# A change to a kernel

A Trainium2 kernel in raw Bass for eight cores. Each change is traced through the code before it is run; then its result is given, and at the end why.

## The inputs

From the reference program:

~~~python
kernel_name = 'mk_vit_tower_d1_tok_img4096_r4_a9e5e8'
~~~

The reference program's inputs, by name, type and shape, before any split over the cores:

~~~text
x: float32 [32, 64, 64, 2]
L0_tok_A_abslog: float32 [64, 64]
L0_tok_A_phase: float32 [64, 64]
L0_attn_Wq: float32 [1024, 4096]
L0_attn_Wk: float32 [1024, 1024]
L0_attn_Wv: float32 [1024, 1024]
L0_attn_Wo: float32 [4096, 1024]
L0_ffn_gate_w: float32 [8, 1024]
L0_ffn_base_w: float32 [1024, 1024]
L0_ffn_base_b: float32 [1024]
L0_ffn_lora_A: float32 [8, 16, 1024]
L0_ffn_lora_B: float32 [8, 1024, 16]
~~~

## The kernel

This version passes the check below. Parts that the changes do not touch are left out, as marked.

~~~python
from contextlib import ExitStack
import numpy as np
import concourse.bass as bass
from concourse import mybir
F32 = mybir.dt.float32
F16 = mybir.dt.float16
BF16 = mybir.dt.bfloat16
ALU = mybir.AluOpType
ACT = mybir.ActivationFunctionType
X = mybir.AxisListType.X
CORES = 8
P = 128
BATCH, POS, NST = 32, 64, 64
SEQS = BATCH // CORES
HID = 1024
HALF = HID // 2
TOK = SEQS * POS
TILES = TOK // P
KC = HID // P
HEADS, KVH, DH = 32, 8, 128
GRP = HEADS // KVH
H2 = GRP // 2
QW, KVW = GRP * DH, 2 * DH
GW = QW + KVW
STEPS = KVH * TILES
NE, RANK = 8, 16
ER = NE * RANK
AGW = ER + NE
PARTS = (F16, BF16)
SCORE = 1.0 / float(np.sqrt(DH))
LORA_SCALE = 2.0
EPS = 1e-5
BIG = 1e30
COARSE = 16
FINE = HID // COARSE
HH = P // NST
HJ = POS // HH
CHUNK = 8
CHUNKS = HJ // CHUNK
MC = COARSE + 1
MAGIC = 12582912.0
PI = float(np.pi)
PAIRS = KC // 2
AUX = ["ag"] + [("base", c) for c in range(KC)] + ["lb"]
AUX_PER_GROUP = 2
PIECES, GROUP_END, AUX_END = [], [], {}
for g in range(KVH):
    PIECES += [("w", g, i) for i in range(PAIRS)]
    GROUP_END.append(len(PIECES))
# ... lines 50 to 53 left out
STAGE = 4
SLOT = 2 * GW
WO_N = HEADS // 2
WO_RING = 6
WO_LAG = 4
WO_EARLY = 3
def wo_slot(m):
    return m % WO_EARLY if m < 3 * WO_EARLY else m % (2 * WO_EARLY)
def wo_before(m):
    return max((x for x in range(m) if wo_slot(x) == wo_slot(m)), default=None)
WO_AHEAD = 4
WO_TAIL = {(0, "kvB"): [(0, 0), (0, 1)], (0, "t"): [(1, 0)], (0, "pt"): [(1, 1)], (0, "s"): [(2, 0), (2, 1)],
           (1, "v1"): [(3, 0)], (1, "pt"): [(3, 1)]}
WO_ORDER = []
for x in range(WO_AHEAD, WO_N + WO_LAG):
    WO_ORDER += [(1, x - WO_LAG)] + ([(0, x)] if x < WO_N else [])
def constants():
    p = np.arange(P)
    pos = p % POS
    inv = (1.0 / (np.float32(10000.0) ** (2.0 * np.arange(DH // 2, dtype=np.float32) / np.float32(DH)))).astype(np.float32)
    fr = pos[:, None].astype(np.float32) * inv[None, :]
    causal = pos[:, None] >= np.arange(POS)[None, :]
    s, t = p[:, None], p[None, :]
    mid = POS // 2 - 1
    cum = ((s % POS <= t % POS) * 1.0 - (s % POS <= mid) * 1.0) * (s // POS == t // POS) / 16.0
    mult = [FINE * a for a in range(COARSE)] + [1] + list(range(FINE))
    return {
        "ident": np.eye(P, dtype=np.float32),
        "rope": (np.sqrt(SCORE) * np.concatenate([np.cos(fr), np.sin(fr), -np.sin(fr)], axis=1)).astype(np.float32),
        "masks": np.concatenate([np.where(causal, 0.0, -BIG), (pos[:, None] <= np.arange(POS)[None, :]) * 1.0], axis=1).astype(np.float32),
        "cum": cum.astype(np.float32),
        "mult": np.broadcast_to(np.array(mult, np.float32), (P, len(mult))).copy(),
        "before": np.broadcast_to((np.arange(NE)[None, :] < np.arange(NE)[:, None]).astype(np.float32).reshape(1, NE * NE), (P, NE * NE)).copy(),
    }
class Names:
    pass
class Region:
    def __init__(self, tensor, words):
        self.tensor, self.words, self.used = tensor, words, 0
    def take(self, *shape, dt=F32):
        n = int(np.prod(shape))
        w = n if dt == F32 else n // 2
        assert self.used + w <= self.words, (self.used, w, self.words)
        flat = self.tensor[:, self.used:self.used + w]
        self.used += w
        if dt != F32:
            flat = flat.bitcast(dt)
        names = "abcde"[:len(shape)]
        return flat.rearrange(f"p ({' '.join(names)}) -> p {' '.join(names)}", **dict(zip(names, shape)))
def positive(eng, sem, value):
    if value > 0:
        eng.wait_ge(sem, value)
def tokens_stage(nc, io, m):
    sem = m.sem
# ... lines 108 to 112 left out
    h_done = sem("h_done")
    m.h_copied = [sem(f"h_copied{hh}") for hh in range(HH)]
    A = Region(m.work, m.work_words)
    params, cs = A.take(2, HJ), A.take(2, HJ, SEQS)
# ... lines 117 to 122 left out
    B = Region(m.base, m.base_words)
    gre, gim = (B.take(HJ, SEQS, COARSE) for _ in range(2))
    q1, q2, q3, q4 = (B.take(CHUNK, SEQS, COARSE) for _ in range(4))
    own = lambda hh: slice(hh * NST, (hh + 1) * NST)
# ... lines 127 to 135 left out
    def multipliers(act):
        act.dma_start(mult, io["mult"]).then_inc(mult_in, 16)
    def sync(sp):
        sp.dma_start(params.rearrange("p a j -> p (a j)"), io["params"]).then_inc(params_in, 16)
        sp.dma_start(cs.rearrange("p r j c -> p (r j c)"), io["x"]).then_inc(c_in, 16)
    def decays(pool):
        pool.wait_ge(params_in, 16)
        pool.wait_ge(mult_in, 16)
        nc.gpsimd.tensor_tensor(d1, by_coarse(la), mc, ALU.mult).then_inc(dec_arg, 1)
        for q in range(CHUNKS):
            nc.gpsimd.tensor_tensor(d2[:, chunk(q), :], by_fine(la, q), mf, ALU.mult).then_inc(dec_arg, 1)
    def powers(pool):
        pool.wait_ge(dec_done, 1)
        pool.wait_ge(coarse_trig, 1)
        nc.gpsimd.tensor_tensor(pim, s1[:, :, 0:COARSE], d1[:, :, 0:COARSE], ALU.mult).then_inc(coarse_done, 1)
        nc.gpsimd.tensor_tensor(pre, c1[:, :, 0:COARSE], d1[:, :, 0:COARSE], ALU.mult).then_inc(coarse_done, 1)
    def factors(pool, q):
        pool.wait_ge(coeffs, 1)
        pool.wait_ge(coarse_done, 2)
        positive(pool, g_im, q)
        nc.gpsimd.tensor_tensor(q3, outer(0, q), inner(pim, q), ALU.mult)
        nc.gpsimd.tensor_tensor(q4, outer(1, q), inner(pre, q), ALU.mult).then_inc(g_pool, 1)
        pool.wait_ge(fine_trig, q + 1)
        pool.wait_ge(dec_done, q + 2)
        nc.gpsimd.tensor_tensor(s2[:, chunk(q), :], s2[:, chunk(q), :], d2[:, chunk(q), :], ALU.mult).then_inc(fine_im, 1)
# ... lines 161 to 174 left out
    def decay_coarse(act):
        act.wait_ge(dec_arg, 1)
        nc.scalar.activation(d1, d1, ACT.Exp).then_inc(dec_done, 1)
    def decay_fine(act):
        for q in range(CHUNKS):
            act.wait_ge(dec_arg, q + 2)
            nc.scalar.activation(d2[:, chunk(q), :], d2[:, chunk(q), :], ACT.Exp).then_inc(dec_done, 1)
    def trig_coarse(act):
        a = nc.scalar.activation
        act.wait_ge(coarse_turns, 1)
        a(c1, t1, ACT.Abs).then_inc(mags, 1)
        a(s1, t1, ACT.Sin, scale=-2 * PI)
        act.wait_ge(mags, 1)
        a(c1, c1, ACT.Sin, bias=m.halfpi[:], scale=-2 * PI).then_inc(coarse_trig, 1)
    def trig_fine(act, q):
        a = nc.scalar.activation
        act.wait_ge(fine_turns, q + 1)
        a(c2[:, chunk(q), :], t2[:, chunk(q), :], ACT.Abs).then_inc(mags, 1)
        a(s2[:, chunk(q), :], t2[:, chunk(q), :], ACT.Sin, scale=-2 * PI)
        act.wait_ge(mags, q + 2)
        a(c2[:, chunk(q), :], c2[:, chunk(q), :], ACT.Sin, bias=m.halfpi[:], scale=-2 * PI).then_inc(fine_trig, 1)
    def copied(q, hh):
        return m.hT[own(hh)].rearrange("p a (c j) -> p j c a", c=SEQS)[:, chunk(q)], pH[hh][q]
    def copy(act, q, hh):
        act.wait_ge(h_done, q + 1)
        dst, src = copied(q, hh)
        nc.scalar.activation(dst, src, ACT.Copy).then_inc(m.h_copied[hh], 1)
    def copy_dve(dve, q, hh):
        dve.wait_ge(h_done, q + 1)
        dst, src = copied(q, hh)
        nc.vector.tensor_copy(dst, src).then_inc(m.h_copied[hh], 1)
    def vector(dve):
        v = nc.vector
        count = [0]
        def done(ins):
            count[0] += 1
            ins.then_inc(link, 1)
            return count[0]
        def after(c):
            dve.wait_ge(link, c)
        def reduced(t, k, angle, by, signal):
            after(done(v.tensor_tensor(t, angle, by, ALU.mult)))
            after(done(v.tensor_scalar(k, t, MAGIC, None, ALU.add)))
            f = lambda x: x.rearrange("p j n -> p (j n)")
            v.scalar_tensor_tensor(f(t), f(k), MAGIC, f(t), ALU.subtract, ALU.subtract).then_inc(signal, 1)
        def fine(q):
            reduced(t2[:, chunk(q), :], c2[:, chunk(q), :], by_fine(u, q), mf, fine_turns)
        def fine_real(q):
            dve.wait_ge(fine_trig, q + 1)
            dve.wait_ge(dec_done, q + 2)
            v.tensor_tensor(c2[:, chunk(q), :], c2[:, chunk(q), :], d2[:, chunk(q), :], ALU.mult).then_inc(fine_re, 1)
        def factor(q):
            positive(dve, g_re, q)
            v.tensor_tensor(q1, outer(0, q), inner(pre, q), ALU.mult)
            after(done(v.tensor_tensor(q2, outer(1, q), inner(pim, q), ALU.mult)))
            v.tensor_tensor(gre[:, chunk(q)], q1, q2, ALU.subtract).then_inc(g_re, 1)
            fine_real(q)
            dve.wait_ge(g_pool, q + 1)
            f = lambda x: x.rearrange("p j c a -> p (j c a)")
            v.scalar_tensor_tensor(f(gim[:, chunk(q)]), f(q3), -1.0, f(q4), ALU.mult, ALU.subtract).then_inc(g_im, 1)
# ... lines 235 to 281 left out
def norm_stage(nc, io, m):
    sem = m.sem
# ... lines 284 to 288 left out
    TURNS = COARSE // 4
    B = Region(m.base, m.base_words)
# ... lines 291 to 295 left out
    R = [m.bank[4 + i] for i in range(4)]
    pX = [[m.bank[2 * t + j][:].rearrange("p (c n) -> p c n", c=4) for j in range(2)] for t in range(TILES)]
    half = lambda j: slice(j * HALF, (j + 1) * HALF)
    def rows(pe):
        for hh in range(HH):
            pe.wait_ge(m.h_copied[hh], CHUNKS)
        for a in range(COARSE):
            last = nc.tensor.transpose(R[a // TURNS][:, (a % TURNS) * P:(a % TURNS + 1) * P], m.hT[:, a, :], m.ident[:])
            if a % TURNS == TURNS - 1:
                last.then_inc(rows_done, 1)
    def kept(t, i):
        n = TURNS * FINE
        return (m.ht[:, t, i * n:(i + 1) * n].rearrange("p (a b) -> p a b", a=TURNS),
                R[i][:].rearrange("p (a x b) -> p x a b", a=TURNS, x=HH)[:, t])
    def keep(act, t, i):
        act.wait_ge(rows_done, i + 1)
        dst, src = kept(t, i)
        nc.scalar.activation(dst, src, ACT.Copy).then_inc(kept_rows[t], 1)
    def moments(dve, t, i):
        n = TURNS * FINE
        dve.wait_ge(kept_rows[t], i + 1)
        nc.vector.bn_stats(st[:, t, i, :], m.ht[:, t, i * n:(i + 1) * n]).then_inc(stats, 1)
    def variances(dve):
        v = nc.vector
        dve.wait_ge(stats, TILES * COARSE // TURNS)
        for t in range(TILES):
            v.memset(carry[:, t:t + 1], 0.0)
            last = v.bn_aggr(mv[:, t, :], st[:, t])
        last.then_inc(var_ready, 1)
    def root(act):
        act.wait_ge(var_ready, 1)
        nc.scalar.activation(sd[:], mv[:, :, 1:2], ACT.Sqrt, bias=m.eps[:]).then_inc(sd_ready, 1)
    def normalise(dve):
        v = nc.vector
        dve.wait_ge(sd_ready, 1)
        v.reciprocal(rs[:], sd[:]).then_inc(rs_ready, 1)
        dve.wait_ge(rs_ready, 1)
        dve.wait_ge(var_ready, 1)
        v.scalar_tensor_tensor(shift[:], mv[:, 1, 0:1], -1.0, rs[:, 1, :], ALU.mult, ALU.mult).then_inc(shift_ready, 1)
        for j in range(2):
            v.tensor_scalar(xn[:, 0, half(j)], m.ht[:, 0, half(j)], mv[:, 0, 0:1], rs[:, 0, :], ALU.subtract, ALU.mult).then_inc(xn_ready[0], 1)
    def normalise_act(act):
        act.wait_ge(shift_ready, 1)
        for j in range(2):
            nc.scalar.activation(xn[:, 1, half(j)], m.ht[:, 1, half(j)], ACT.Identity, bias=shift[:], scale=rs[:, 1, :]).then_inc(xn_ready[1], 1)
    def transposes(pe):
        for j in range(2):
            for t in range(TILES):
                pe.wait_ge(xn_ready[t], j + 1)
                for c in range(4 * j, 4 * j + 4):
                    last = nc.tensor.transpose(pX[t][j][:, c % 4, :], xn[:, t, c * P:(c + 1) * P], m.ident[:])
                last.then_inc(x_t, 1)
    def columns(x, t, j):
        return x[:, 4 * j:4 * j + 4, :].rearrange("p k (c x j) -> p x k c j", c=SEQS, x=HH)[:, t]
    def features(t, j):
        return pX[t][j].rearrange("p k (c j) -> p k c j", c=SEQS)
    def high(act, j):
        for t in range(TILES):
            act.wait_ge(x_t, TILES * j + t + 1)
            nc.scalar.activation(columns(m.xh, t, j), features(t, j), ACT.Copy).then_inc(x_hi, 1)
    def low(dve, j):
        for t in range(TILES):
            dve.wait_ge(x_hi, TILES * j + t + 1)
            nc.vector.tensor_tensor(columns(m.xl, t, j), features(t, j), columns(m.xh, t, j), ALU.subtract).then_inc(x_lo, 1)
# ... lines 360 to 362 left out
def weights_stage(nc, io, m):
    sem = m.sem
# ... lines 365 to 381 left out
    def split(eng, count):
        positive(eng, w_first, min(count, PAIRS))
        positive(eng, w_ready, count - PAIRS)
    def load(eng, k):
        staged, _, src = parts(k)
        split(eng, k - STAGE + 1)
        eng.dma_start(staged, src).then_inc(w_in[k % STAGE], 16)
    def high(act, k):
        staged, dst, _ = parts(k)
        act.wait_ge(w_in[k % STAGE], 16 * (k // STAGE + 1))
        if PIECES[k][0] == "w":
            positive(act, m.q_done, (PIECES[k][1] - 1) * TILES)
        nc.scalar.activation(dst[0], staged, ACT.Copy).then_inc(w_high, 1)
    def low_pool(pool, k):
        staged, dst, _ = parts(k)
        pool.wait_ge(w_high, k + 1)
        nc.gpsimd.tensor_tensor(dst[1], staged, dst[0], ALU.subtract).then_inc(w_first, 1)
    def low(dve, k):
        staged, dst, _ = parts(k)
        dve.wait_ge(w_high, k + 1)
        nc.vector.tensor_tensor(dst[1], staged, dst[0], ALU.subtract).then_inc(w_ready, 1)
    m.weights_split = split
    return dict(load=load, high=high, low=low, low_pool=low_pool)
def wo_weights_stage(nc, io, m):
    sem = m.sem
    wo_in = [sem(f"wo_in{i}") for i in range(2 * WO_EARLY)]
    wo_high, wo_low = sem("wo_high"), sem("wo_low")
    m.wo_used = sem("wo_used")
    N = 2 * HID
    D = Region(m.work, m.work_words)
# ... lines 412 to 418 left out
    def low_done(eng, x):
        eng.wait_ge(wo_low, x + 1)
    def load(eng, x):
        slot, before = wo_slot(x), wo_before(x)
        if before is not None:
            low_done(eng, before)
        elif slot < WO_EARLY:
            m.weights_split(eng, len(PIECES))
        else:
            eng.wait_ge(m.o_copied, STEPS)
        turn = sum(wo_slot(y) == slot for y in range(x))
        eng.dma_start(slots[slot].rearrange("p (i n) -> p i n", i=2), io["wo"][x]).then_inc(wo_in[slot], 16)
    def high(act, x):
        slot = wo_slot(x)
        act.wait_ge(wo_in[slot], 16 * sum(wo_slot(y) == slot for y in range(x + 1)))
        if x < WO_RING:
            act.wait_ge(m.q_done, STEPS - TILES if x < per else STEPS)
        else:
            act.wait_ge(m.wo_used, x - WO_RING + 1)
        nc.scalar.activation(m.WoS[x % WO_RING][0], slots[slot], ACT.Copy).then_inc(wo_high, 1)
    def low(dve, x):
        slot, part = wo_slot(x), m.WoS[x % WO_RING]
        dve.wait_ge(wo_high, x + 1)
        nc.vector.tensor_tensor(part[1], slots[slot], part[0], ALU.subtract).then_inc(wo_low, 1)
    return dict(load=load, high=high, low=low, low_done=low_done)
def attention_stage(nc, io, m):
    sem, bank = m.sem, m.bank
    ident, rope, masks, cum, xh, xl = m.ident, m.rope, m.masks, m.cum, m.xh, m.xl
    W = Region(m.work, m.work_words)
    KV = W.take(2, TILES, KVW)
    K, V = KV[:, :, :, 0:DH], KV[:, :, :, DH:KVW]
    kx, gate, Ek, eGn = (W.take(TILES, DH) for _ in range(4))
    eG, KR, KD = (W.take(2, TILES, DH) for _ in range(3))
    kt1, kt2 = (W.take(TILES, 2, DH // 2) for _ in range(2))
    qnb, qsum, qrs = (W.take(2, GRP) for _ in range(3))
    knb, ksum, krs = (W.take(TILES) for _ in range(3))
    snb, ssum, srs = (W.take(2, 4) for _ in range(3))
    E, QR, QD = (W.take(2, GRP, DH) for _ in range(3))
    t1, t2 = (W.take(GRP, 2, DH // 2) for _ in range(2))
    QT, ET = W.take(2, 2, GRP, POS, dt=F16), W.take(2, GRP, POS)
    KRT, KDT = W.take(2, P, dt=F16), W.take(P)
    Lm, Es, PR = (W.take(2, 4, POS) for _ in range(3))
    PT = W.take(2, H2 * P)
    QP, KVP = bank[0:2], bank[2][:].rearrange("p (t d) -> p t d", t=TILES)
    TQ, TE = (bank[i][:].rearrange("p (h d) -> p h d", h=GRP) for i in (3, 4))
    KG = bank[5][:].rearrange("p (i d) -> p i d", i=4)
    G, KRP, KDP = KG[:, 0:TILES, :], KG[:, TILES, :], KG[:, TILES + 1, :]
    SC, PTP = bank[6][:, 0:4 * POS].rearrange("p (j t) -> p j t", j=4), bank[6][:, 0:H2 * P]
    LT = bank[6][:, 4 * POS:].rearrange("p (h t) -> p h t", h=GRP)
    OP = bank[7][:].rearrange("p (b h t) -> p b h t", b=2, h=GRP)
    own = lambda b: slice(b * POS, (b + 1) * POS)
    kv_done, kv_copied, q_done = sem("kv_done"), sem("kv_copied"), sem("q_done")
    qmax_ready, q_read, qexp_done, q_roped, qrs_ready, q_decayed = (sem(n) for n in
        ("qmax_ready", "q_read", "qexp_done", "q_roped", "qrs_ready", "q_decayed"))
    kmax_ready, kexp_done, k_terms, k_roped, krs_ready, k_decayed = (sem(n) for n in
        ("kmax_ready", "kexp_done", "k_terms", "k_roped", "krs_ready", "k_decayed"))
    kabs_done, knegexp_done, kln_done, gate_ready, G_done, eG_done = (sem(n) for n in
        ("kabs_done", "knegexp_done", "kln_done", "gate_ready", "G_done", "eG_done"))
    t_done, kt_done, qt_copied, kt_high, kt_copied, qt_low = (sem(n) for n in
        ("t_done", "kt_done", "qt_copied", "kt_high", "kt_copied", "qt_low"))
    sc_done, smax_ready, sexp_done, srs_ready, p_ready = (sem(n) for n in
        ("sc_done", "smax_ready", "sexp_done", "srs_ready", "p_ready"))
    pt_done, pt_copied, o_half, o_done, o_copied = (sem(n) for n in ("pt_done", "pt_copied", "o_half", "o_done", "o_copied"))
    mask_ready = sem("mask_ready")
    m.kv_copied, m.q_done, m.o_copied, m.q_read, m.qexp_done, m.qt_copied, m.qt_low = (
        kv_copied, q_done, o_copied, q_read, qexp_done, qt_copied, qt_low)
    m.kt_copied, m.pt_copied = kt_copied, pt_copied
    def run(even, odd, fns, beside):
        for n in range(STEPS + 3):
            for name, lag in (odd if n % 2 else even):
                if lag is None:
                    if n // TILES < KVH:
                        fns[name](n // TILES)
                elif 0 <= n - lag < STEPS:
                    fns[name](n - lag, (n - lag) % 2)
                beside(n, name)
    def constants_low(pool):
        pool.wait_ge(m.ident_in, 16)
        nc.gpsimd.tensor_copy(m.identb[:], ident[:]).then_inc(mask_ready, 1)
        pool.wait_ge(m.consts_in, 48)
        nc.gpsimd.tensor_copy(m.maskb[:], masks[:, 0, :]).then_inc(mask_ready, 1)
    def tensor(pe, beside):
        mm = nc.tensor.matmul
        def project(out, g, t, cols, chunks):
            tok = slice(t * P, (t + 1) * P)
            for c in chunks:
                wv = [m.Wg[g % 2][i][:, c, cols] for i in range(2)]
                mm(out, xh[:, c, tok], wv[0], start=(c == 0), stop=False, skip_group_check=True)
                mm(out, xh[:, c, tok], wv[1], start=False, stop=False, skip_group_check=True)
                last = mm(out, xl[:, c, tok], wv[0], start=False, stop=(c == KC - 1), skip_group_check=True)
            return last
        def kv(g, t):
            positive(pe, kv_copied, g)
            for i in range(PAIRS):
                m.weights_split(pe, GROUP_END[g] - PAIRS + i + 1)
                if g == 0 and t == 0:
                    pe.wait_ge(m.x_split, TILES * (i // 2 + 1))
                last = project(KVP[:, t, :], g, t, slice(QW, GW), range(2 * i, 2 * i + 2))
            last.then_inc(kv_done, 1)
        def kv_second(g):
            if g == 0:
                kv(0, 0)
            kv(g, 1)
        def kv_first(g):
            if g + 1 < KVH:
                kv(g + 1, 0)
        def transposes(n, p):
            g, t = n // TILES, n % TILES
            pe.wait_ge(q_roped, n + 1)
            pe.wait_ge(q_decayed, n + 1)
            pe.wait_ge(k_roped, g + 1)
            pe.wait_ge(k_decayed, g + 1)
            positive(pe, qt_copied, 2 * n)
            positive(pe, kt_copied, n)
            positive(pe, qt_low, n)
            nc.tensor.transpose(KRP, KR[:, g % 2, t, :], ident[:])
            nc.tensor.transpose(KDP, KD[:, g % 2, t, :], ident[:]).then_inc(kt_done, 1)
            for h in range(GRP):
                nc.tensor.transpose(TQ[:, h, :], QR[:, p, h, :], ident[:])
            for h in range(GRP):
                last = nc.tensor.transpose(TE[:, h, :], QD[:, p, h, :], ident[:])
            last.then_inc(t_done, 1)
        def q(n, p, chunks):
            return project(QP[p][:], n // TILES, n % TILES, slice(0, QW), chunks)
        def q_first(n, p):
            if n >= 2:
                pe.wait_ge(q_read, n - 1)
                pe.wait_ge(qexp_done, n - 1)
            q(n, p, range(KC // 2))
        def q_fifth(n, p):
            q(n, p, [KC // 2])
        def q_sixth(n, p):
            q(n, p, [KC // 2 + 1])
        def q_last(n, p):
            q(n, p, range(KC - 2, KC)).then_inc(q_done, 1)
        def cumulate(g):
            pe.wait_ge(gate_ready, g + 1)
            positive(pe, eG_done, g)
            positive(pe, kt_copied, TILES * g)
            mm(G.rearrange("p t d -> p (t d)"), cum[:], gate[:].rearrange("p t d -> p (t d)"), start=True, stop=True,
               skip_group_check=True).then_inc(G_done, 1)
        def scores(n, p):
            if n == 0:
                pe.wait_ge(mask_ready, 2)
            positive(pe, pt_copied, n)
            mm(SC, m.identb[:], m.maskb[:].unsqueeze(1).broadcast_to([P, 4, POS]), start=True, stop=False, skip_group_check=True)
            pe.wait_ge(qt_copied, 2 * (n + 1))
            pe.wait_ge(qt_low, n + 1)
            pe.wait_ge(kt_copied, n + 1)
            for hp in range(H2):
                for b in range(2):
                    rows = lambda x: QT[:, x, b, 2 * hp:2 * hp + 2, :].rearrange("p h t -> p (h t)")
                    for i, (x, y) in enumerate(((0, 0), (0, 1), (1, 0))):
                        mm(SC[:, 2 * hp + b, :], rows(x), KRT[:, y, own(b)], start=False, stop=(i == 2), skip_group_check=True)
            for b in range(2):
                last = mm(LT[own(b)].rearrange("p h t -> p (h t)"), KDT[:, own(b)], ET[:, b].rearrange("p h t -> p (h t)"),
                          start=True, stop=True, skip_group_check=True)
            last.then_inc(sc_done, 1)
        def p_transpose(n, p):
            pe.wait_ge(p_ready, n + 1)
            for hp in range(H2):
                last = nc.tensor.transpose(PTP[:, hp * P:(hp + 1) * P], PR[:, p, 2 * hp:2 * hp + 2, :].rearrange("p b t -> p (b t)"), ident[:])
            last.then_inc(pt_done, 1)
        def values(n, p, b, done):
            mm(OP[:, b].rearrange("p h t -> p (h t)"), V[own(b), (n // TILES) % 2, n % TILES, :], PT[own(b), p, :],
               start=True, stop=True, skip_group_check=True).then_inc(done, 1)
        def v_first(n, p):
            pe.wait_ge(pt_copied, n + 1)
            positive(pe, o_copied, n)
            values(n, p, 0, o_half)
        def v_second(n, p):
            pe.wait_ge(o_half, n + 1)
            values(n, p, 1, o_done)
        pe.wait_ge(m.consts_in, 48)
        run([("kvB", None), ("v1", 3), ("qa", 0), ("t", 1), ("q5", 0), ("pt", 2), ("q6", 0), ("qc", 0), ("s", 1), ("G", None), ("v0", 2)],
            [("v1", 3), ("qa", 0), ("q5", 0), ("q6", 0), ("qc", 0), ("t", 1), ("pt", 2), ("kvA", None), ("s", 1), ("v0", 2)],
            {"kvA": kv_first, "kvB": kv_second, "qa": q_first, "G": cumulate, "q5": q_fifth, "q6": q_sixth, "qc": q_last, "t": transposes,
             "s": scores, "pt": p_transpose, "v0": v_first, "v1": v_second}, beside)
    def scalar(act, beside):
        a = nc.scalar.activation
        def q_exp(n, p):
            act.wait_ge(q_done, n + 1)
            act.wait_ge(qmax_ready, n + 1)
            positive(act, q_decayed, n - 1)
            for h in range(GRP):
                last = a(E[:, p, h, :], QP[p][:, h * DH:(h + 1) * DH], ACT.Exp, bias=qnb[:, p, h:h + 1],
                         accum_out=qsum[:, p, h:h + 1])
            last.then_inc(qexp_done, 1)
        def s_exp(n, p):
            act.wait_ge(smax_ready, n + 1)
            positive(act, p_ready, n - 1)
            for j in range(4):
                last = a(Es[:, p, j, :], SC[:, j, :], ACT.Exp, bias=snb[:, p, j:j + 1], accum_out=ssum[:, p, j:j + 1])
            last.then_inc(sexp_done, 1)
        def kv_copy(g):
            act.wait_ge(kv_done, TILES * (g + 1))
            if g >= 2:
                act.wait_ge(k_roped, g - 1)
                act.wait_ge(gate_ready, g - 1)
                act.wait_ge(o_done, TILES * (g - 1))
            a(KV[:, g % 2], KVP, ACT.Copy).then_inc(kv_copied, 1)
        def gates(g):
            act.wait_ge(kv_copied, g + 1)
            positive(act, gate_ready, g)
            a(kx, K[:, g % 2], ACT.Abs).then_inc(kabs_done, 1)
            act.wait_ge(kabs_done, g + 1)
            a(kx, kx, ACT.Exp, scale=-1.0).then_inc(knegexp_done, 1)
            act.wait_ge(knegexp_done, g + 1)
            a(kx, kx, ACT.Ln, bias=1.0).then_inc(kln_done, 1)
        def k_exp(g):
            act.wait_ge(kmax_ready, g + 1)
            positive(act, k_decayed, g)
            for t in range(TILES):
                last = a(Ek[:, t, :], K[:, g % 2, t, :], ACT.Exp, bias=knb[:, t:t + 1], accum_out=ksum[:, t:t + 1])
            last.then_inc(kexp_done, 1)
        def t_copy(n, p):
            act.wait_ge(kt_done, n + 1)
            positive(act, sc_done, n)
            a(KRT[:, 0, :], KRP, ACT.Copy)
            a(KDT, KDP, ACT.Copy).then_inc(kt_high, 1)
            act.wait_ge(t_done, n + 1)
            for src, dst in ((TQ, QT[:, 0]), (TE, ET[:])):
                a(dst.rearrange("p b h t -> p h b t"), src[:].rearrange("p h (b t) -> p h b t", b=2), ACT.Copy).then_inc(qt_copied, 1)
        def decays(g):
            act.wait_ge(G_done, g + 1)
            positive(act, q_decayed, TILES * (g - 1))
            positive(act, k_decayed, g)
            a(eG[:, g % 2], G, ACT.Exp)
            a(eGn, G, ACT.Exp, scale=-1.0).then_inc(eG_done, 1)
        def o_copy(n, p):
            act.wait_ge(o_done, n + 1)
            g, t = n // TILES, n % TILES
            for x in range(HH):
                dst = m.oT[:, x, g * GRP:(g + 1) * GRP, 2 * t * HJ:2 * (t + 1) * HJ].rearrange("p h (b j) -> p b h j", b=2)
                last = a(dst, OP[:, :, :, x * HJ:(x + 1) * HJ], ACT.Copy, scale=0.5)
            last.then_inc(o_copied, 1)
        run([("qe", 1), ("se", 2), ("kvc", None), ("kg", None), ("o", 3), ("tc", 1), ("ke", None), ("d", None)],
            [("qe", 1), ("se", 2), ("o", 3), ("tc", 1)],
            {"kvc": kv_copy, "kg": gates, "ke": k_exp, "d": decays, "qe": q_exp, "tc": t_copy, "se": s_exp, "o": o_copy}, beside)
    def vector(dve, beside):
        v = nc.vector
        def rope_tab(table, dims):
            for _ in range(len(dims) - len(table.shape)):
                table = table.unsqueeze(1)
            return table.broadcast_to(dims)
        cos, sines = rope[:, 0, :], rope[:, 1:3, :]
        def q_max(n, p):
            dve.wait_ge(q_done, n + 1)
            positive(dve, qexp_done, n - 1)
            v.tensor_reduce(qnb[:, p, :], QP[p][:].rearrange("p (h d) -> p h d", h=GRP), X, ALU.max, negate=True).then_inc(qmax_ready, 1)
        def q_rope(n, p):
            q4 = QP[p][:].rearrange("p (h x d) -> p h x d", h=GRP, x=2)
            dims = [P, GRP, 2, DH // 2]
            dve.wait_ge(qexp_done, n + 1)
            positive(dve, q_roped, n)
            v.tensor_tensor(t1[:], q4, rope_tab(cos, dims), ALU.mult)
            v.tensor_tensor(t2[:, :, ::-1, :], q4, rope_tab(sines, dims), ALU.mult).then_inc(q_read, 1)
            dve.wait_ge(q_read, n + 1)
            positive(dve, t_done, n - 1)
            v.tensor_tensor(QR[:, p].rearrange("p h d -> p (h d)"), t1[:].rearrange("p h x d -> p (h x d)"),
                            t2[:].rearrange("p h x d -> p (h x d)"), ALU.add).then_inc(q_roped, 1)
        def q_decay(n, p):
            g, t = n // TILES, n % TILES
            dve.wait_ge(qexp_done, n + 1)
            dve.wait_ge(eG_done, g + 1)
            v.reciprocal(qrs[:, p, :], qsum[:, p, :]).then_inc(qrs_ready, 1)
            dve.wait_ge(qrs_ready, n + 1)
            positive(dve, t_done, n - 1)
            for h in range(GRP):
                last = v.scalar_tensor_tensor(QD[:, p, h, :], E[:, p, h, :], qrs[:, p, h:h + 1], eG[:, g % 2, t, :], ALU.mult, ALU.mult)
            last.then_inc(q_decayed, 1)
        def s_soft(n, p):
            dve.wait_ge(sc_done, n + 1)
            positive(dve, pt_copied, n - 1)
            v.scalar_tensor_tensor(Lm[:, p], LT, BIG, masks[:, 1, :].unsqueeze(1).broadcast_to([P, GRP, POS]), ALU.min, ALU.mult)
            positive(dve, sexp_done, n - 1)
            v.tensor_reduce(snb[:, p, :], SC, X, ALU.max, negate=True).then_inc(smax_ready, 1)
        def s_prob(n, p):
            dve.wait_ge(sexp_done, n + 1)
            v.reciprocal(srs[:, p, :], ssum[:, p, :]).then_inc(srs_ready, 1)
            dve.wait_ge(srs_ready, n + 1)
            positive(dve, pt_done, n - 1)
            v.tensor_tensor(PR[:, p], Es[:, p], srs[:, p, :].unsqueeze(2).broadcast_to([P, 4, POS]), ALU.mult).then_inc(p_ready, 1)
        def k_rope(g):
            Kg = K[:, g % 2]
            k4 = Kg.rearrange("p t (x d) -> p t x d", x=2)
            dims = [P, TILES, 2, DH // 2]
            dve.wait_ge(kv_copied, g + 1)
            positive(dve, kexp_done, g)
            v.tensor_reduce(knb, Kg, X, ALU.max, negate=True).then_inc(kmax_ready, 1)
            positive(dve, k_roped, g)
            v.tensor_tensor(kt1[:], k4, rope_tab(cos, dims), ALU.mult)
# ... lines 711 to 718 left out
        def k_tlow(n, p):
            dve.wait_ge(kt_high, n + 1)
            v.tensor_tensor(KRT[:, 1, :], KRP, KRT[:, 0, :], ALU.subtract).then_inc(kt_copied, 1)
        def q_tlow(n, p):
            dve.wait_ge(qt_copied, 2 * n + 1)
            v.tensor_tensor(QT[:, 1].rearrange("p b h t -> p h b t"), TQ[:].rearrange("p h (b t) -> p h b t", b=2),
                            QT[:, 0].rearrange("p b h t -> p h b t"), ALU.subtract).then_inc(qt_low, 1)
        def k_decay(g):
            dve.wait_ge(kexp_done, g + 1)
            dve.wait_ge(eG_done, g + 1)
            v.reciprocal(krs, ksum).then_inc(krs_ready, 1)
            dve.wait_ge(krs_ready, g + 1)
            positive(dve, t_done, TILES * (g - 1))
            for t in range(TILES):
                last = v.scalar_tensor_tensor(KD[:, g % 2, t, :], Ek[:, t, :], krs[:, t:t + 1], eGn[:, t, :], ALU.mult, ALU.mult)
            last.then_inc(k_decayed, 1)
        def pt_add(n, p):
            dve.wait_ge(pt_done, n + 1)
            positive(dve, o_done, n - 1)
            v.tensor_tensor(PT[:, p, :], PTP, Lm[:, p].rearrange("p h t -> p (h t)"), ALU.add).then_inc(pt_copied, 1)
        dve.wait_ge(m.consts_in, 48)
        run([("qm", 1), ("ss", 2), ("qr", 1), ("qd", 1), ("sp", 2), ("kr", None), ("ktl", 1), ("qtl", 1), ("pta", 2)],
            [("qm", 1), ("ss", 2), ("qr", 1), ("kd", None), ("qd", 1), ("sp", 2), ("ktl", 1), ("qtl", 1), ("pta", 2)],
            {"kr": k_rope, "kd": k_decay, "qm": q_max, "qr": q_rope, "qd": q_decay, "ktl": k_tlow, "qtl": q_tlow, "ss": s_soft,
             "sp": s_prob, "pta": pt_add}, beside)
    return dict(tensor=tensor, scalar=scalar, vector=vector, constants_low=constants_low)
def output_stage(nc, io, m, wo):
    sem, bank = m.sem, m.bank
    D = Region(m.work, m.work_words)
    D.used = m.late_words
    xn, lw = D.take(TILES, HID), D.take(TILES, NE, RANK)
    x2h, x2l = D.take(TILES, KC, P, dt=F16), D.take(TILES, KC, P, dt=F16)
    lwh, lwl = D.take(TILES, P, dt=F16), D.take(TILES, P, dt=F16)
    st, mv, sd, rs = D.take(TILES, 2, 6), D.take(TILES, 2), D.take(TILES, 1), D.take(TILES, 1)
    carry = D.take(1)
    lg, ew, sel, rank, wf = (D.take(TILES, NE) for _ in range(5))
    gt, eq = D.take(TILES, NE, NE), D.take(TILES, NE, NE)
    top, ntop, wsum, wr = (D.take(TILES, 1) for _ in range(4))
    Y = [[bank[0], bank[1]], [bank[3], bank[4]]]
    XT = [bank[i][:].rearrange("p (c n) -> p c n", c=4) for i in (5, 6)]
    F = [[bank[7], bank[2]], [bank[3], bank[4]]]
    LG, LWT = bank[0], bank[1]
    y_done = [sem(f"y_done{t}") for t in range(TILES)]
    h2_ready, stats, var_ready, sd_ready, rs_ready, xn_ready, hb_ready = (sem("o_" + n) for n in
        ("h2_ready", "stats", "var_ready", "sd_ready", "rs_ready", "xn_ready", "hb_ready"))
    x_t, x_hi, x_lo, lg_done, top_ready, ew_ready, lw_ready, lw_t, lw_hi, lw_lo, f_done, fin_ready, out_done = (sem("o_" + n) for n in
        ("x_t", "x_hi", "x_lo", "lg_done", "top_ready", "ew_ready", "lw_ready", "lw_t", "lw_hi", "lw_lo", "f_done", "fin_ready", "out_done"))
    link, link2 = sem("o_link"), sem("o_link2")
    cols = lambda y: slice(y * HALF, (y + 1) * HALF)
    def project(pe, t, x, ys=(0, 1)):
        for y in ys:
            if x == 0:
                if t == 0:
                    pe.wait_ge(m.q_read, STEPS - 1 + y)
                    pe.wait_ge(m.qexp_done, STEPS - 1 + y)
                else:
                    pe.wait_ge(m.qt_copied, 2 * STEPS)
                    pe.wait_ge(m.qt_low, STEPS)
            pe.wait_ge(m.o_copied, ((2 * x + 1) // GRP + 1) * TILES)
            wo["low_done"](pe, x)
            for i in range(2):
                head = 2 * x + i
                for part in range(2):
                    w = m.WoS[x % WO_RING][part][:, i * HID + y * HALF:i * HID + (y + 1) * HALF]
                    last = nc.tensor.matmul(Y[t][y][:], m.oT[:, t, head, :], w, start=(head == 0 and part == 0),
                                            stop=(head == HEADS - 1 and part == 1))
        if x == WO_N - 1:
            last.then_inc(y_done[t], 1)
        elif t == 1:
            last.then_inc(m.wo_used, 1)
    def x_transpose(pe, t):
        pe.wait_ge(xn_ready, t + 1)
        if t == 0:
            pe.wait_ge(m.pt_copied, STEPS)
            pe.wait_ge(m.kt_copied, STEPS)
        positive(pe, x_lo, t)
        for c in range(KC):
            last = nc.tensor.transpose(XT[c // 4][:, c % 4, :], xn[:, t, c * P:(c + 1) * P], m.ident[:])
        last.then_inc(x_t, 1)
    def gates(pe, t):
        pe.wait_ge(x_lo, t + 1)
        pe.wait_ge(h2_ready, t + 1)
        positive(pe, lw_ready, t)
        m.weights_split(pe, AUX_END["ag"])
        for c in range(KC):
            nc.tensor.matmul(LG[:, 0:AGW], x2h[:, t, c, :], m.AG[0][:, c, :], start=(c == 0), stop=False)
            nc.tensor.matmul(LG[:, 0:AGW], x2h[:, t, c, :], m.AG[1][:, c, :], start=False, stop=False)
            last = nc.tensor.matmul(LG[:, 0:AGW], x2l[:, t, c, :], m.AG[0][:, c, :], start=False, stop=(c == KC - 1))
        last.then_inc(lg_done, 1)
    def base(pe, t, y):
        mm = nc.tensor.matmul
        if t == 0:
            pe.wait_ge(m.o_copied, STEPS)
            pe.wait_ge(m.kv_copied, KVH)
            m.weights_split(pe, len(PIECES))
        for c in range(KC):
            mm(F[t][y][:], x2h[:, t, c, :], m.BT[0][:, c, cols(y)], start=(c == 0), stop=False)
            mm(F[t][y][:], x2h[:, t, c, :], m.BT[1][:, c, cols(y)], start=False, stop=False)
            mm(F[t][y][:], x2l[:, t, c, :], m.BT[0][:, c, cols(y)], start=False, stop=False)
    def lw_transpose(pe, t):
        pe.wait_ge(lw_ready, t + 1)
        positive(pe, lw_lo, t)
        nc.tensor.transpose(LWT[:, 0:P], lw[:, t].rearrange("p e r -> p (e r)"), m.ident[:]).then_inc(lw_t, 1)
    def lora(pe, t):
        pe.wait_ge(lw_lo, t + 1)
        for y in range(2):
            for i, (w, x) in enumerate(((lwh, 0), (lwh, 1), (lwl, 0))):
                last = nc.tensor.matmul(F[t][y][:], w[:, t, :], m.LB[x][:, cols(y)], start=False, stop=(i == 2))
            last.then_inc(f_done, 1)
    def root(act, t):
        act.wait_ge(var_ready, t + 1)
        nc.scalar.activation(sd[:, t, :], mv[:, t, 1:2], ACT.Sqrt, bias=m.eps[:]).then_inc(sd_ready, 1)
    def high(act, t):
        act.wait_ge(x_t, t + 1)
        for j in range(2):
            nc.scalar.activation(x2h[:, t, 4 * j:4 * j + 4, :], XT[j], ACT.Copy).then_inc(x_hi, 1)
    def weigh(act, t):
        act.wait_ge(top_ready, t + 1)
        nc.scalar.activation(ew[:, t, :], lg[:, t, :], ACT.Exp, bias=ntop[:, t, :]).then_inc(ew_ready, 1)
    def lw_high(act, t):
        act.wait_ge(lw_t, t + 1)
        nc.scalar.activation(lwh[:, t, :], LWT[:, 0:P], ACT.Copy).then_inc(lw_hi, 1)
    v = nc.vector
    def residual(dve, t):
        dve.wait_ge(y_done[t], 1)
        for y in range(2):
            hs = m.ht[:, t, cols(y)]
            v.tensor_tensor(hs, Y[t][y][:], hs, ALU.add).then_inc(h2_ready if y else stats, 1)
        for y in range(2):
            dve.wait_ge(h2_ready if y else stats, t + 1 if y else 2 * t + 1)
            last = v.bn_stats(st[:, t, y, :], m.ht[:, t, cols(y)])
        last.then_inc(stats, 1)
        dve.wait_ge(stats, 2 * t + 2)
        v.memset(carry, 0.0)
        v.bn_aggr(mv[:, t, :], st[:, t]).then_inc(var_ready, 1)
    def normalise(dve, t):
        dve.wait_ge(sd_ready, t + 1)
        v.reciprocal(rs[:, t, :], sd[:, t, :]).then_inc(rs_ready, 1)
        dve.wait_ge(rs_ready, t + 1)
        dve.wait_ge(var_ready, t + 1)
        v.tensor_scalar(xn[:, t, :], m.ht[:, t, :], mv[:, t, 0:1], rs[:, t, :], ALU.subtract, ALU.mult).then_inc(xn_ready, 1)
    def add_bias(pool, t):
        pool.wait_ge(xn_ready, t + 1)
        nc.gpsimd.tensor_tensor(m.ht[:, t, :], m.ht[:, t, :], m.bias[:], ALU.add).then_inc(hb_ready, 1)
    def low(dve, t):
        for j in range(2):
            dve.wait_ge(x_hi, 2 * t + j + 1)
            last = v.tensor_tensor(x2l[:, t, 4 * j:4 * j + 4, :], XT[j], x2h[:, t, 4 * j:4 * j + 4, :], ALU.subtract)
        last.then_inc(x_lo, 1)
    def gating(dve, t):
        dve.wait_ge(lg_done, t + 1)
        count = [6 * t]
        def step(ins):
            count[0] += 1
            ins.then_inc(link, 1)
            dve.wait_ge(link, count[0])
# ... lines 875 to 879 left out
        step(v.tensor_tensor(eq[:, t], other, me, ALU.is_equal))
        v.tensor_scalar(ntop[:, t, :], top[:, t, :], -1.0, None, ALU.mult).then_inc(top_ready, 1)
        step(v.tensor_tensor(eq[:, t], eq[:, t], m.before[:], ALU.mult))
        step(v.tensor_tensor(gt[:, t], gt[:, t], eq[:, t], ALU.add))
# ... lines 884 to 888 left out
        def step(ins):
            count[0] += 1
            ins.then_inc(link2, 1)
            dve.wait_ge(link2, count[0])
# ... lines 893 to 898 left out
    def lw_low(dve, t):
        dve.wait_ge(lw_hi, t + 1)
        v.tensor_tensor(lwl[:, t, :], LWT[:, 0:P], lwh[:, t, :], ALU.subtract).then_inc(lw_lo, 1)
    def finish(dve, t):
        dve.wait_ge(hb_ready, t + 1)
        for y in range(2):
            dve.wait_ge(f_done, 2 * t + y + 1)
            hs = m.ht[:, t, cols(y)]
            v.tensor_tensor(hs, F[t][y][:], hs, ALU.add).then_inc(fin_ready, 1)
    def store(eng, t):
        for y in range(2):
            eng.wait_ge(fin_ready, 2 * t + y + 1)
            eng.dma_start(io["out"][t * P:(t + 1) * P, cols(y)], m.ht[:, t, cols(y)]).then_inc(out_done, 16)
    def stored(eng):
        eng.wait_ge(out_done, 16 * 2 * TILES)
# ... lines 914 to 917 left out
def build(nc, io):
    with ExitStack() as ctx:
        m = Names()
        m.sb = lambda name, shape, dt=F32: ctx.enter_context(nc.sbuf_tensor(name, shape, dt))
        m.sem = lambda name: ctx.enter_context(nc.semaphore(name))
# ... lines 923 to 926 left out
        m.oT_words = m.sb("oT", [P, TILES * HEADS * P // 2])
# ... lines 928 to 931 left out
        m.oT = m.oT_words[:].bitcast(BF16).rearrange("p (t h n) -> p t h n", t=TILES, h=HEADS)
# ... lines 933 to 938 left out
        m.cum, m.before, m.bias = m.sb("cum", [P, P]), m.sb("before", [P, NE, NE]), m.sb("bias", [P, HID])
        m.eps, m.halfpi = m.sb("eps", [P, 1]), m.sb("halfpi", [P, 1])
        m.bank = [ctx.enter_context(nc.psum_tensor(f"bank{i}", [P, HALF], F32)) for i in range(8)]
# ... lines 942 to 979 left out
        def _(pool):
            tok["decays"](pool)
            tok["powers"](pool)
            for q in range(CHUNKS):
                tok["factors"](pool, q)
            for k in range(PAIRS):
                wts["low_pool"](pool, k)
            att["constants_low"](pool)
            pool.wait_ge(late_in, 32)
            for t in range(TILES):
                out["add_bias"](pool, t)
# ... lines 991 to 996 left out
            def between(n, name):
                for x, y in WO_TAIL.get((n - STEPS, name), []):
                    out["project"](pe, 0, x, (y,))
# ... lines 1000 to 1038 left out
            def between(n, name):
                for k in highs.get((n, name), []):
                    wts["high"](act, k)
                for x in wo_highs.get((n, name), []):
                    wo["high"](act, x)
# ... lines 1044 to 1069 left out
            def between(n, name):
                for k in lows.get((n, name), []):
                    wts["low"](dve, k)
                for x in wo_lows.get((n, name), []):
                    wo["low"](dve, x)
# ... lines 1075 to 1092 left out
def kernel(x, L0_tok_A_abslog, L0_tok_A_phase, L0_attn_Wq, L0_attn_Wk, L0_attn_Wv, L0_attn_Wo, L0_ffn_gate_w, L0_ffn_base_w,
# ... lines 1094 to 1113 left out
    C = np.asarray(x).reshape(CORES, SEQS, HH, HJ, NST, 2).transpose(0, 2, 4, 5, 3, 1).reshape(CORES, P, 2 * HJ * SEQS)
    maps = [{**shared, "x": flat(C[i])} for i in range(CORES)]
    nc = Bacc("TRN2", target_bir_lowering=False, num_devices=1)
    io = {k: nc.dram_tensor(f"in_{k}", a.shape, mybir.dt.from_np(a.dtype), kind="ExternalInput").ap() for k, a in maps[0].items()}
    io["out"] = nc.dram_tensor("out_rows", (TOK, HID), F32, kind="ExternalOutput").ap()
    build(nc, io)
    maps = [{f"in_{k}": a for k, a in one.items()} for one in maps]
    done = run_bass_kernel_spmd(nc, maps, core_ids=list(range(CORES)))
# ... lines 1122 to 1124 left out
~~~

## The check

Each version is built for the chip and then run in the instruction-level simulator with its race detector on. The run must end, and the outputs must be finite and agree with the reference within bounds. A version can fail by a data race, a semaphore race, a deadlock, NaN or inf, wrong values, a read of memory that it has not written, or a refusal by the build. The simulator fills memory that was never written with NaN and refuses most reads of bytes that still belong to an earlier tile.

## Change 1, to the kernel above

~~~diff
--- before.py
+++ after.py
@@ -63,7 +63,7 @@
     return max((x for x in range(m) if wo_slot(x) == wo_slot(m)), default=None)
 WO_AHEAD = 4
 WO_TAIL = {(0, "kvB"): [(0, 0), (0, 1)], (0, "t"): [(1, 0)], (0, "pt"): [(1, 1)], (0, "s"): [(2, 0), (2, 1)],
-           (1, "v1"): [(3, 0)], (1, "pt"): [(3, 1)]}
+           (1, "v"): [(3, 0)], (1, "pt"): [(3, 1)]}
 WO_ORDER = []
 for x in range(WO_AHEAD, WO_N + WO_LAG):
     WO_ORDER += [(1, x - WO_LAG)] + ([(0, x)] if x < WO_N else [])
@@ -465,7 +465,7 @@
     G, KRP, KDP = KG[:, 0:TILES, :], KG[:, TILES, :], KG[:, TILES + 1, :]
     SC, PTP = bank[6][:, 0:4 * POS].rearrange("p (j t) -> p j t", j=4), bank[6][:, 0:H2 * P]
     LT = bank[6][:, 4 * POS:].rearrange("p (h t) -> p h t", h=GRP)
-    OP = bank[7][:].rearrange("p (b h t) -> p b h t", b=2, h=GRP)
+    OP = [bank[i][:, 0:GRP * POS].rearrange("p (h t) -> p h t", h=GRP) for i in (7, 4)]
     own = lambda b: slice(b * POS, (b + 1) * POS)
     kv_done, kv_copied, q_done = sem("kv_done"), sem("kv_copied"), sem("q_done")
     qmax_ready, q_read, qexp_done, q_roped, qrs_ready, q_decayed = (sem(n) for n in
@@ -478,7 +478,7 @@
         ("t_done", "kt_done", "qt_copied", "kt_high", "kt_copied", "qt_low"))
     sc_done, smax_ready, sexp_done, srs_ready, p_ready = (sem(n) for n in
         ("sc_done", "smax_ready", "sexp_done", "srs_ready", "p_ready"))
-    pt_done, pt_copied, o_half, o_done, o_copied = (sem(n) for n in ("pt_done", "pt_copied", "o_half", "o_done", "o_copied"))
+    pt_done, pt_copied, o_done, o_copied = (sem(n) for n in ("pt_done", "pt_copied", "o_done", "o_copied"))
     mask_ready = sem("mask_ready")
     m.kv_copied, m.q_done, m.o_copied, m.q_read, m.qexp_done, m.qt_copied, m.qt_low = (
         kv_copied, q_done, o_copied, q_read, qexp_done, qt_copied, qt_low)
@@ -531,6 +531,7 @@
             positive(pe, qt_copied, 2 * n)
             positive(pe, kt_copied, n)
             positive(pe, qt_low, n)
+            positive(pe, o_copied, n - 1)
             nc.tensor.transpose(KRP, KR[:, g % 2, t, :], ident[:])
             nc.tensor.transpose(KDP, KD[:, g % 2, t, :], ident[:]).then_inc(kt_done, 1)
             for h in range(GRP):
@@ -579,21 +580,17 @@
             for hp in range(H2):
                 last = nc.tensor.transpose(PTP[:, hp * P:(hp + 1) * P], PR[:, p, 2 * hp:2 * hp + 2, :].rearrange("p b t -> p (b t)"), ident[:])
             last.then_inc(pt_done, 1)
-        def values(n, p, b, done):
-            mm(OP[:, b].rearrange("p h t -> p (h t)"), V[own(b), (n // TILES) % 2, n % TILES, :], PT[own(b), p, :],
-               start=True, stop=True, skip_group_check=True).then_inc(done, 1)
-        def v_first(n, p):
+        def values(n, p):
             pe.wait_ge(pt_copied, n + 1)
             positive(pe, o_copied, n)
-            values(n, p, 0, o_half)
-        def v_second(n, p):
-            pe.wait_ge(o_half, n + 1)
-            values(n, p, 1, o_done)
+            for b in range(2):
+                mm(OP[b].rearrange("p h t -> p (h t)"), V[own(b), (n // TILES) % 2, n % TILES, :], PT[own(b), p, :],
+                   start=True, stop=True, skip_group_check=True).then_inc(o_done, 1)
         pe.wait_ge(m.consts_in, 48)
-        run([("kvB", None), ("v1", 3), ("qa", 0), ("t", 1), ("q5", 0), ("pt", 2), ("q6", 0), ("qc", 0), ("s", 1), ("G", None), ("v0", 2)],
-            [("v1", 3), ("qa", 0), ("q5", 0), ("q6", 0), ("qc", 0), ("t", 1), ("pt", 2), ("kvA", None), ("s", 1), ("v0", 2)],
+        run([("kvB", None), ("qa", 0), ("t", 1), ("q5", 0), ("pt", 2), ("q6", 0), ("qc", 0), ("s", 1), ("G", None), ("v", 2)],
+            [("qa", 0), ("q5", 0), ("q6", 0), ("qc", 0), ("t", 1), ("pt", 2), ("kvA", None), ("s", 1), ("v", 2)],
             {"kvA": kv_first, "kvB": kv_second, "qa": q_first, "G": cumulate, "q5": q_fifth, "q6": q_sixth, "qc": q_last, "t": transposes,
-             "s": scores, "pt": p_transpose, "v0": v_first, "v1": v_second}, beside)
+             "s": scores, "pt": p_transpose, "v": values}, beside)
     def scalar(act, beside):
         a = nc.scalar.activation
         def q_exp(n, p):
@@ -615,7 +612,7 @@
             if g >= 2:
                 act.wait_ge(k_roped, g - 1)
                 act.wait_ge(gate_ready, g - 1)
-                act.wait_ge(o_done, TILES * (g - 1))
+                act.wait_ge(o_done, 2 * TILES * (g - 1))
             a(KV[:, g % 2], KVP, ACT.Copy).then_inc(kv_copied, 1)
         def gates(g):
             act.wait_ge(kv_copied, g + 1)
@@ -646,13 +643,13 @@
             a(eG[:, g % 2], G, ACT.Exp)
             a(eGn, G, ACT.Exp, scale=-1.0).then_inc(eG_done, 1)
         def o_copy(n, p):
-            act.wait_ge(o_done, n + 1)
+            act.wait_ge(o_done, 2 * (n + 1))
             g, t = n // TILES, n % TILES
-            for x in range(HH):
-                dst = m.oT[:, x, g * GRP:(g + 1) * GRP, 2 * t * HJ:2 * (t + 1) * HJ].rearrange("p h (b j) -> p b h j", b=2)
-                last = a(dst, OP[:, :, :, x * HJ:(x + 1) * HJ], ACT.Copy, scale=0.5)
+            for b in range(2):
+                dst = m.oT[:, :, g * GRP:(g + 1) * GRP, (2 * t + b) * HJ:(2 * t + b + 1) * HJ]
+                last = a(dst, OP[b].rearrange("p h (x j) -> p x h j", x=HH), ACT.Copy, scale=0.5)
             last.then_inc(o_copied, 1)
-        run([("qe", 1), ("se", 2), ("kvc", None), ("kg", None), ("o", 3), ("tc", 1), ("ke", None), ("d", None)],
+        run([("qe", 1), ("se", 2), ("o", 3), ("kvc", None), ("kg", None), ("tc", 1), ("ke", None), ("d", None)],
             [("qe", 1), ("se", 2), ("o", 3), ("tc", 1)],
             {"kvc": kv_copy, "kg": gates, "ke": k_exp, "d": decays, "qe": q_exp, "tc": t_copy, "se": s_exp, "o": o_copy}, beside)
     def vector(dve, beside):
@@ -734,7 +731,7 @@
             last.then_inc(k_decayed, 1)
         def pt_add(n, p):
             dve.wait_ge(pt_done, n + 1)
-            positive(dve, o_done, n - 1)
+            positive(dve, o_done, 2 * (n - 1))
             v.tensor_tensor(PT[:, p, :], PTP, Lm[:, p].rearrange("p h t -> p (h t)"), ALU.add).then_inc(pt_copied, 1)
         dve.wait_ge(m.consts_in, 48)
         run([("qm", 1), ("ss", 2), ("qr", 1), ("qd", 1), ("sp", 2), ("kr", None), ("ktl", 1), ("qtl", 1), ("pta", 2)],
~~~

### Trace

1. The hunks in order.
 - `WO_TAIL`: key `(1, "v1")` becomes `(1, "v")`. This places `project(0, 3, y=0)`, which writes bank 0.
 - `OP`: one view of bank 7 becomes two views, 256 fp32 columns each, of banks 7 and 4.
 - The semaphore `o_half` goes.
 - `transposes`: adds `positive(pe, o_copied, n - 1)`.
 - `v_first` and `v_second` become `values`, with two matmuls that each add 1 to `o_done`. The tensor lists lose `v1` and rename `v0` to `v`.
 - `kv_copy`: waits `o_done` at `2 * TILES * (g - 1)`.
 - `o_copy`: waits `2 * (n + 1)` and loops over `b` instead of `x`.
 - Scalar even list: `o` moves ahead of `kvc` and `kg`.
 - `pt_add`: waits `o_done` at `2 * (n - 1)`.

2. Constants: SEQS 4, TOK 256, TILES 2, KVH 8, so STEPS is 16 and `run` covers n = 0..18. HH is 2, HJ 32, GRP 4, POS 64. GRP * POS = 256 columns is 1 KiB, half a bank. For each `b`, the matmul contracts 64 partitions of V into 128 output partitions by 256 columns, which fits a bank.

3. The `o_done` counts. `values(n)` adds 2, so after step n the total is 2(n+1). `o_copy(n)` waits for exactly that. `pt_add(n)` waits 2(n-1), so steps 0..n-2 are finished and `PT[:, p]` is free. `kv_copy(g)` at g = 2 waits 4, which is steps 0 and 1, the users of V slot 0. At g = 7 it waits 24, steps 0..11, and group 5 is steps 10 and 11. All three match the doubled unit.

4. Does removing `o_half` let two row tiles collide? The matmul with `b = 0` reads partitions 0-63 and `b = 1` reads 64-127, which are different row tiles. The Trainium skill's PSUM page says different row tiles may not access one bank at the same time. Here they write bank 7 and bank 4, so no bank is shared. Both are TensorE instructions; the tensor-engine page says matmuls complete in program order, so the `o_done` value is not ambiguous.

5. Bank 4 is also `TE`, by `TQ, TE = (bank[i]... for i in (3, 4))`. In iteration n, PE runs `t(n-1)`, `s(n-1)`, then `v(n-2)`. Can `v` overwrite a `TE` still being copied? `scores(n-1)` waits `pe.wait_ge(qt_copied, 2 * (n + 1))` with its own argument, that is 2n, so both copies of step n-1 are complete before `v(n-2)`. Trip n = 2: `s(1)` waits 4, then `v(0)` writes bank 4. Trip n = 16: `s(15)` waits 32, then `v(14)`. Trip n = 17 has no new `t`, and `v(15)` follows the same completed copies.

6. The other direction: can `t` overwrite an `OP[1]` not yet copied? `t(n)` runs in iteration n+1; the latest `values` before it is step n-2, in iteration n. The added wait `positive(pe, o_copied, n - 1)` requires copies 0..n-2. For t(2), `o_copied` reaches 1 after `o(0)`. For t(15) it reaches 14, which is steps 0..13, and `v(13)` ran in iteration 15. This closes. `values(n)` itself waits `o_copied` n, so the preceding step is copied.

7. Deadlock question: `t(n)` in iteration n+1 needs `o(n-2)`, which ScalarE issues in that same iteration. Ahead of it are `qe(n)`, needing `q_done` n+1 (PE iteration n) and `qmax_ready`, and `se(n-1)`, needing `smax_ready` n from `sc_done` n (also PE iteration n). `o(n-2)` needs `v(n-2)`, PE iteration n. No printed wait reaches PE work after `t(n)`. With `o` now before `kvc`, the chain does not depend on `kv_done` of that iteration. The hooks that place `wts["high"]` by name are left out, so how the moved `o` shifts them is not visible.

8. `o_copy` indexing. Old: for each x, destination `2t*HJ:2(t+1)*HJ` split as (b j), source columns `x*HJ:(x+1)*HJ`. New: for each b, destination `(2t+b)*HJ` for 32 columns over all x, source `p h (x j) -> p x h j`. Both sides are [128, 2, 4, 32], and element (x, h, b, j) maps to the same place. Both activations run on ScalarE and only the last increments; the queue is strict FIFO. `scale=0.5` is kept.

9. `WO_TAIL` at n = 17 (odd list). `pt` now comes before `v`, so `project(0, 3, (1,))` runs before `project(0, 3, (0,))`. They accumulate in banks 1 and 0 respectively, with `start` only at head 0, so the swap does not alter either sum. Both wait for `low_done(3)` and `o_copied` 4, already met or waited for at that point previously.

10. After the loop, who next writes bank 4? `Y = [[bank[0], bank[1]], [bank[3], bank[4]]]`, so `project(pe, 1, 0)` with y = 1 writes bank 4. `WO_ORDER` begins at x = 4 with `(1, 0)`, so this is the first tail projection of tile 1. Is it ordered after `o(15)` has read `OP[1]`? Its waits for t = 1, x = 0 are `m.qt_copied` at 32, `m.qt_low` at 16, `m.o_copied` at `((2 * x + 1) // GRP + 1) * TILES` = (0 + 1) * 2 = 2, and `low_done(0)`, which is `wo_low` 1.

11. `qt_copied` 32 and `qt_low` 16 protected bank 4 while it only held `TE`; both were met before `v(15)` wrote it. `o_copied` 2 was met many steps earlier. The last PE wait on `o_copied` is 15 in `v(15)`, covering copies 0..14. ScalarE's `o(15)` waits `o_done` 32 and then reads bank 7 and bank 4, raising `o_copied` to 16. None of the projection's waits asks for 16.

12. Could another wait supply that order indirectly? `wo_low` 1 comes from `low(0)`, already consumed by `WO_TAIL`'s `(0, 0)` projection in iteration 16, before `v(15)`. Printed waits for `o_copied` 16 are in `base`, which needs normalised tile data from completed projections, and in `wo` loads of slots 3 and above, first x = 9. The tail order puts `(1, 0)` ahead of those. The exact PE lines after the loop are left out, but the diff does not alter them, and `project` prints its own waits.

13. The projection starts with `start=(head == 0 and part == 0)`, so it overwrites bank 4 columns 0-511, including the 256 columns `o(15)` reads with `b = 1`. PE reaches it after eight matmuls at most following `v(15)`: four of `(3, 0)` and four of y = 0. ScalarE may be later. Even where timing spares the data, the accesses have no ordering edge, and the PSUM page makes simultaneous access to the bank by two engines a collision.

14. Weighing: in-loop sharing of bank 4, the counts, shapes and the progress chain close. The end of the loop does not: a TensorE write to bank 4 by `project(1, 0)`, y = 1, is unordered with ScalarE's final read of `OP[1]`. The absent edge is there on every schedule, so the race detector should report it before any value comparison. The residual doubt is the left-out tail lines. Forecast: a data race.

Verdict before the run: it fails with a data race (chance of passing: 7 in 100).

### Result

The version failed with a data race.

~~~text
PsumBankConflict: PSUM bank conflict (core 0): Activation READ(bank4) and the earlier PE WRITE(bank4) both use PSUM bank 4, partitions 0-31, and nothing orders them: the earlier instruction is PE instruction #1440 and engine Activation is only synchronized with PE instructions through #1428.
Prior Instruction I-2194 :  PE Matmult out=[dt.float32@bank4_set:[[512, 128], [1, 512]]] in=[dt.bfloat16@group0_set+3584:[[12288, 128], [1, 512]], dt.bfloat16@oT_set+4224:[[8192, 128], [1, 128]]] start_tensor_calc=False stop_tensor_calc=False tile_size=(128, 128) tile_position=(0, 0)  update:S[wo_used]++1
Current Instruction I-3442 : ACT Activation out=[dt.bfloat16@oT_set+3680:[[8192, 128], [4096, 2], [128, 4], [1, 32]]] in=[dt.float32@bank4_set:[[512, 128], [32, 2], [64, 4], [1, 32]], 0, 0.5, 0] func=ActivationFunctionType.Copy  update:S[o_copied]++1
~~~

## Trying a fix

Steps 10 to 13. PE #1440, the matmul adding to `wo_used`, ends `project(1, 0)` with y = 1 in bank 4; I-3442 is `o(15)` with b = 1 reading `OP[1]`. Only a wait for `o_copied` at STEPS before that half orders them; bank 3 needs none.

~~~diff
--- before.py
+++ after.py
@@ -772,4 +772,5 @@
                     pe.wait_ge(m.qt_copied, 2 * STEPS)
                     pe.wait_ge(m.qt_low, STEPS)
+                    positive(pe, m.o_copied, y * STEPS)
             pe.wait_ge(m.o_copied, ((2 * x + 1) // GRP + 1) * TILES)
             wo["low_done"](pe, x)
~~~

Count 16 of `o_copied` comes only with the last copy, so bank 4 is read before `start` overwrites it. The new risk is a deadlock, if ScalarE needed `wo_used` before `o(15)`. The message rules that out: Activation was synchronized only through #1428, while the first `wo_used` comes from #1440. `base` already waits for 16 before bank 7. What remains is a fault later in the tail that this one hid. Chance of passing: 91 in 100.

The patched version passed the check.

The run confirms the wait: no conflict remains and no deadlock appears. It does not separate the wait for y = 1 from one on both halves, and the patched version was not run on a chip. The patch cures the fault and gives up only the freedom to start that half before the last copy. The cause's "Only a wait for `o_copied` at STEPS" is too strong: a wait on any signal that is itself ordered after the last copy would order them too. No other printed place needs mending.

## Why change 1 failed

A write into a PSUM bank and quadrant must be ordered behind the last earlier read there by each other engine, whichever buffer of the bank that read takes. The Trainium skill's PSUM page gives the hardware side: TensorE and ScalarE may not access one bank and quadrant at once.

Before the change `OP` lay in bank 7 alone. Its next user after the loop is `F[0][0]`, and `base` waits `m.o_copied` at `STEPS`; bank 4 held only `TE`, which `qt_copied` covers.

A chip could be harmed: colliding readers mostly get wrong data, and even without overlap in time the projection could overwrite values before they are copied. Not run.

The trace in hindsight. Steps 10 and 13 decided it, and they hold. Step 13's count agrees with the message: #1428 fits the second matmul of `v(15)`, and #1440 is twelve later, four of `(3, 0)`, four of y = 0 and four of y = 1.

Step 12 leaves `project` itself out of its list of waits for `o_copied` 16: it asks for 16 at x = 14 and 15. Both come after `(1, 0)`, so the conclusion stands.

Step 11 is false in crediting `qt_low` 16 to bank 4: `q_tlow` reads `TQ`, which is bank 3, and of the two only `qt_copied` covers `TE`. Its "last PE wait on `o_copied`" is the largest, not the last: the `(3, 0)` projection after `v(15)` waits for 4.

Steps 7 and 12 rested partly on left-out lines; the patched version's pass bears out that the moved `o` brings no deadlock.

To carry over. When a change puts a new buffer in a PSUM bank, list every later writer of that bank, including the next stage, and check that its waits, or earlier ones on its engine, cover the new buffer's last reader and not only the old one's.
